# A change to a kernel

A Trainium2 kernel in raw Bass. Each change is traced through the code before it is run; then its result is given, and at the end why.

## The kernel

This version passes the check below. Parts that the changes do not touch are left out, as marked.

~~~python
from contextlib import ExitStack
import concourse.bass as bass
from concourse import mybir
F32 = mybir.dt.float32
F32R = mybir.dt.float32r
BF16 = mybir.dt.bfloat16
I32 = mybir.dt.int32
ALU = mybir.AluOpType
ACT = mybir.ActivationFunctionType
AX = mybir.AxisListType
P = 128
B = 8
N = 1024
F = 64
E = 64
NT = N // P
BP = B // 2
BF = B * F
HALF = N // 2
# ... lines 20 to 53 left out
def program(nc, x_nat, x_tr, adj_tr, h_nat, h_tr, consts, weights, w01, w2, emb_bias, out):
    ctx = ExitStack()
    with ctx:
        def sb(name, shape, dt=F32):
            return ctx.enter_context(nc.sbuf_tensor(name, shape, dt))
        stage_sems = []
        def sem(name):
            stage_sems.append(nc.alloc_semaphore(name))
            return stage_sems[-1]
# ... lines 63 to 66 left out
        PS = ctx.enter_context(nc.psum_tensor("PS", [P, 8, 512], F32))
        ADJH = sb("ADJH", [P, NT, N], F32R)
        ADJL = sb("ADJL", [P, NT, N], F32R)
# ... lines 70 to 91 left out
        def tile(t):
            return slice(t * P, (t + 1) * P)
# ... lines 94 to 157 left out
        RAW = arena[:, 3 * SLOT:4 * SLOT].rearrange("p (r n) -> p r n", n=N)
        EX = feature_major(0)
        ET = arena[:, SLOT:2 * SLOT].rearrange("p (t q c) -> p t q c", t=NT, q=BP)
        maskT = arena[:, 4 * SLOT:4 * SLOT + N]
        limT = arena[:, 4 * SLOT + N:4 * SLOT + 2 * N]
        eff = arena[:, 4 * SLOT + 2 * N:4 * SLOT + 2 * N + NT * E]
        P1 = arena[:, 4 * SLOT + 2 * N + NT * E:4 * SLOT + 3 * N].rearrange("p (t e) -> p t e", e=E)
        LOT, HIT = (arena[:, 4 * SLOT + 3 * N + i * NT * (ROUNDS + 1):4 * SLOT + 3 * N + (i + 1) * NT * (ROUNDS + 1)]
                    for i in range(2))
        hN = arena[:, 4 * SLOT + 3 * N:4 * SLOT + 3 * N + NT * E].rearrange("p (t e) -> p t e", e=E)
        limN = arena[:, 4 * SLOT + 3 * N + NT * E:5 * SLOT].rearrange("p (t e) -> p t e", e=E)
# ... lines 169 to 197 left out
        consts_in, weights_in, xT_in, x_in, hT_in, hN_in, one_ready = (
            sem(s) for s in ("consts_in", "weights_in", "xT_in", "x_in", "hT_in", "hN_in", "one_ready"))
        adj_in = [sem(f"adj_in{i}") for i in range(4)]
        adjh_ready, adjl_ready, rest_seen, rest_ready, xwh_ready = (
            sem(s) for s in ("adjh_ready", "adjl_ready", "rest_seen", "rest_ready", "xwh_ready"))
        h_ready, h_out, xw_ready, xw_out = sem("h_ready"), sem("h_out"), sem("xw_ready"), sem("xw_out")
        hT_ready, hT_outA, hT_outD = sem("hT_ready"), sem("hT_outA"), sem("hT_outD")
        mask_ready = sem("mask_ready")
        s_ready, s_copied, s_out, ex_max, ex_done = sem("s_ready"), sem("s_copied"), sem("s_out"), sem("ex_max"), sem("ex_done")
        hg_ready, hg_out = sem("hg_ready"), sem("hg_out")
        ind_ready, ind_scale, ind_out = sem("ind_ready"), sem("ind_scale"), sem("ind_out")
        et_ready, et_outA, et_outD = sem("et_ready"), sem("et_outA"), sem("et_outD")
        rz_ready, agg_ready, agg_out, aex_done, he_ready = (
            sem(s) for s in ("rz_ready", "agg_ready", "agg_out", "aex_done", "he_ready"))
        heT_ready, heT_out, fce_ready, the_done, se_ready, sm_ready, seB_ready, seB_out = (
            sem(s) for s in ("heT_ready", "heT_out", "fce_ready", "the_done", "se_ready", "sm_ready", "seB_ready", "seB_out"))
        zero_set, dstep, degT_ready, kq_ready, first_ready, sl = (
            sem(s) for s in ("zero_set", "dstep", "degT_ready", "kq_ready", "first_ready", "sl"))
        dn = [0]
        with nc.Block() as block:
            @block.sync
            def _(sp):
                for q in range(BP):
                    sp.dma_start(XT[:, q, :], x_tr[q * P:(q + 1) * P, :]).then_inc(xT_in, 16)
                for t in range(NT):
                    if t >= 4:
                        sp.wait_ge(adjl_ready, t - 3)
                    sp.dma_start(RAW[:, t % 4, :], adj_tr[t * P:(t + 1) * P, :]).then_inc(adj_in[t % 4], 16)
# ... lines 226 to 238 left out
            def _(act):
# ... lines 240 to 244 left out
                def split_adj(t):
                    act.wait_ge(adj_in[t % 4], 16 * (t // 4 + 1))
                    act.activation(ADJH[:, t, :], RAW[:, t % 4, :], ACT.Copy).then_inc(adjh_ready, 1)
                for t in range(NT):
                    act.wait_ge(h_ready, t + 1)
                    act.activation(HP[:, t, :], PS[:, (2 * t) % 4, :], ACT.Copy, bias=1.0).then_inc(h_out, 1)
                    act.wait_ge(xw_ready, t + 1)
                    act.activation(XWH[:, t, :], PS[:, (2 * t + 1) % 4, :], ACT.Copy).then_inc(xwh_ready, 1)
                for q in range(BP):
                    act.wait_ge(hT_ready, 2 * q + 1)
                    act.activation(HT[:, q, 0:HALF], PS[:, 4 + (2 * q) % 4, :], ACT.Copy).then_inc(hT_outA, 1)
                    split_adj(q)
                for q in range(BP):
                    for half in range(2):
                        u = 2 * q + half
                        act.wait_ge(s_ready, u + 1)
                        act.activation(EX[:, q, half * HALF:(half + 1) * HALF], PS[:, 4 + u % 4, :],
                                       ACT.Copy).then_inc(s_copied, 1)
# ... lines 263 to 272 left out
                act.activation(HM[:, :, 0:B], PS[:, 0, 0:NT * B].rearrange("p (t b) -> p t b", b=B),
                               ACT.Copy, scale=0.5).then_inc(hg_out, 1)
                def industry_out(t):
                    act.wait_ge(ind_scale, t + 1)
                    act.activation(IND[:, t, :], PS[:, 2 + t % 2, :], ACT.Copy, bias=1.0,
                                   scale=rdg[:, t:t + 1]).then_inc(ind_out, 1)
                for q in range(BP):
                    act.wait_ge(et_ready, q + 1)
                    act.activation(ET[:, 0:4, q, :], PS[:, 4 + 2 * (q % 2), :].rearrange("p (t c) -> p t c", c=P),
                                   ACT.Copy).then_inc(et_outA, 1)
                act.wait_ge(agg_ready, 1)
                act.wait_ge(rz_ready, 1)
                for q in range(BP):
                    for par in range(2):
                        r = slice(64 * par, 64 * par + 64)
                        ins = act.activation(AG[r, q, :], PS[r, 4, q * P + 64 * par:q * P + 64 * par + 64],
                                             ACT.Copy, scale=rZ[r, q:q + 1])
# ... lines 290 to 295 left out
                act.activation(HET[:, :, :], PS[:, 5, 0:2 * P].rearrange("p (a c) -> p a c", c=P),
                               ACT.Copy).then_inc(heT_out, 1)
# ... lines 298 to 304 left out
                act.activation(SEB[:, :, :], PS[:, 5, :].rearrange("p (b e) -> p b e", e=E), ACT.Copy).then_inc(seB_out, 1)
# ... lines 306 to 308 left out
            def _(dve):
# ... lines 310 to 325 left out
                for q in range(BP):
                    dve.wait_ge(hT_ready, 2 * q + 2)
                    dve.tensor_copy(HT[:, q, HALF:N], PS[:, 4 + (2 * q + 1) % 4, :]).then_inc(hT_outD, 1)
# ... lines 329 to 526 left out
        NST = arena[:, 4 * SLOT + 3 * N + BF:4 * SLOT + 3 * N + BF + ROUND].rearrange("p (c n) -> p c n", n=P)
# ... lines 528 to 538 left out
        fold_ready, agh_ready, agl_ready, agn_ready, hph_ready, hpl_ready = (
            sem(s) for s in ("fold_ready", "agh_ready", "agl_ready", "agn_ready", "hph_ready", "hpl_ready"))
        ns_half, ns_ready, r_ready, nt_ready, nst_out, est_ready, sT_ready, self_ready, nsg_ready, selg_ready, small_ready = (
            sem(s) for s in ("ns_half", "ns_ready", "r_ready", "nt_ready", "nst_out", "est_ready", "sT_ready", "self_ready",
                             "nsg_ready", "selg_ready", "small_ready"))
        ts_ready, lg_ready, thh_ready, xc_ready, be_ready, cc_ready, gath_ready, m_ready, z_ready, e_ready, t_ready, w_ready = (
            sem(s) for s in ("ts_ready", "lg_ready", "thh_ready", "xc_ready", "be_ready", "cc_ready", "gath_ready", "m_ready",
                             "z_ready", "e_ready", "t_ready", "w_ready"))
        acc_done, acc_out, rn_ready, g_done = (sem(s) for s in ("acc_done", "acc_out", "rn_ready", "g_done"))
# ... lines 548 to 557 left out
        with nc.Block() as block:
            @block.sync
            def _(sp):
                sp.dma_start(XN.rearrange("p t (b f) -> p t b f", f=F),
                             x_nat.rearrange("(t p) b f -> p t b f", p=P)).then_inc(x_in, 16)
                sp.wait_ge(x_in, 16)
# ... lines 564 to 715 left out
            def _(act):
                first = first_rounds(act)
                def high(t):
                    act.activation(HPH[:, t, :], HP[:, t, :], ACT.Copy).then_inc(hph_ready, 1)
                def edges_out(dst, done):
                    act.activation(dst[:, :, :], PS[:, 6, 0:ROUND].rearrange("p (c n) -> p c n", n=P), ACT.Copy).then_inc(done, 1)
                def nodes_copy():
                    act.activation(NSG[:, :, :], NSF[:, :, :], ACT.Copy).then_inc(nsg_ready, 1)
                def tanh():
                    act.activation(TH[:, :, :], TS[:, :, 0:B], ACT.Tanh).then_inc(thh_ready, 1)
                def sigmoid():
                    act.activation(BE[:, :, :], TH[:, :, :], ACT.Copy, scale=0.5, bias=0.5).then_inc(be_ready, 1)
# ... lines 728 to 730 left out
                act.activation(AGS[:, :], PS[:, 7, :], ACT.Copy).then_inc(agh_ready, 1)
                high(0)
                act.wait_ge(agl_ready, 1)
                act.activation(AGM1[:, :], bits(AGS[:, :]), ACT.Copy, scale=-1.0).then_inc(agn_ready, 1)
# ... lines 735 to 745 left out
                for t in range(NT):
                    with act.Fori(first[t], first[t + 1]) as j:
# ... lines 748 to 752 left out
                        act.activation(NST[:, :, :], PS[:, 6, 0:ROUND].rearrange("p (c n) -> p c n", n=P), ACT.Copy).then_inc(nst_out, 1)
# ... lines 754 to 772 left out
                    act.activation(GN[:, t, :], PS[:, 4, :], ACT.Copy)
                    act.activation(ZS[:, t, :], PS[:, 7, ZN_AT:ZN_AT + B], ACT.Copy).then_inc(acc_out, 1)
# ... lines 775 to 804 left out
        th_diff, gT_r, iT_r, gT_o, iT_o, fc_ready, tn_done, av_done, kap_ready, gx_ready, kap_scaled, ig_scaled, ig_ready = (
            sem(s) for s in ("th_diff", "gT_r", "iT_r", "gT_o", "iT_o", "fc_ready", "tn_done", "av_done", "kap_ready",
                             "gx_ready", "kap_scaled", "ig_scaled", "ig_ready"))
        xr_ready, x1_centredP, x1_centredD, x1_doneP, x1_doneD = (
            sem(s) for s in ("xr_ready", "x1_centredP", "x1_centredD", "x1_doneP", "x1_doneD"))
# ... lines 810 to 812 left out
        with nc.Block() as block:
# ... lines 814 to 866 left out
            def _(act):
                def features_out(q):
                    for ready, dst, bank, done in ((gT_r, q % 2, 0, gT_o), (iT_r, 2 + q % 2, 2, iT_o)):
# ... lines 870 to 872 left out
                        act.activation(FT[:, dst, :], PS[:, bank:bank + 2, :].rearrange("p a c -> p (a c)"), ACT.Copy,
# ... lines 874 to 925 left out
                        turn(b // 2 + 1)
                    if b >= 1:
                        score(b - 1)
                score(B - 1)
        free_semaphores()
        X1T = feature_major(0)
        VH = rounded("VH", 5 * SLOT, [P, NT, BF])
        VL = rounded("VL", 6 * SLOT, [P, NT, BF])
        AV = node_major(1)
        KT = [arena[:, 4 * SLOT + i * N:4 * SLOT + (i + 1) * N] for i in range(2)]
        QT = [arena[:, 4 * SLOT + (2 + i) * N:4 * SLOT + (3 + i) * N] for i in range(2)]
        RING = 4
        EF = [arena[:, at * SLOT + j * N:at * SLOT + (j + 1) * N] for at in (2, 5) for j in range(4)]
        OT = [arena[:, 6 * SLOT + i * N:6 * SLOT + (i + 1) * N] for i in range(2)]
        PAIRS = BP * NT
        SMALLS = [arena[:, 6 * SLOT + 2 * N + i * 2 * PAIRS:6 * SLOT + 2 * N + (i + 1) * 2 * PAIRS].rearrange("p (i a) -> p i a", a=2)
                  for i in range(3)]
        NMX, ZZ, RZ = SMALLS
        AVN = arena[:, 6 * SLOT + 3 * N:6 * SLOT + 3 * N + RING * 2 * F].rearrange("p (r a f) -> p r a f", a=2, f=F)
        xT1_ready, xT1_outA, xT1_outD, v_ready, v_h, v_out, av1_ready, av1_outA, av1_outD = (
            sem(s) for s in ("xT1_ready", "xT1_outA", "xT1_outD", "v_ready", "v_h", "v_out", "av1_ready", "av1_outA", "av1_outD"))
        k_ready, k_out, q_ready, q_out, s1_ready, max_ready, p_ready = (
            sem(s) for s in ("k_ready", "k_out", "q_ready", "q_out", "s1_ready", "max_ready", "p_ready"))
        rz1_ready, avn_ready, pv_done, o_copied, oT_ready, o_out, centred, centredD, x2_done, x2_doneD = (
            sem(s) for s in ("rz1_ready", "avn_ready", "pv_done", "o_copied", "oT_ready", "o_out",
                             "centred", "centredD", "x2_done", "x2_doneD"))
        LAG = 2
        fills = [("K", 0), ("Q", 0)]
        for i in range(PAIRS):
            fills += [("S", 2 * i), ("S", 2 * i + 1)]
            if i % NT == 2 and i // NT + 1 < BP:
                fills.append(("K", i // NT + 1))
            if i % NT == 4 and i // NT + 1 < BP:
                fills.append(("Q", i // NT + 1))
            if i % NT == 3 and i // NT >= 1:
                fills.append(("T", i // NT - 1))
        fills.append(("T", BP - 1))
        def banks(kind, i):
            at = 2 * (fills.index((kind, i)) % 3)
            return PS[:, at:at + 2, :]
# ... lines 966 to 977 stand in the diff
            def _(pe):
                rest = pe.value_load(has_rest[0:1, 0:1], min_val=0, max_val=1)
                for t in range(NT):
                    if t >= 4:
                        pe.wait_ge(xT1_outD if t % 2 else xT1_outA, (t - 4) // 2 + 1)
                    for q in range(BP):
                        ins = pe.transpose(PS[:, t % 4, tile(q)], X1[:, t, tile(q)], ident)
                    ins.then_inc(xT1_ready, 1)
                pe.wait_ge(xT1_outA, 4)
                pe.wait_ge(xT1_outD, 4)
                for t in range(NT):
                    if t >= 2:
                        pe.wait_ge(v_out, t - 1)
                    for q in range(BP):
                        ins = pe.matmul(PS[:, 4 + t % 2, tile(q)], X1T[:, q, tile(t)], wt(W_V, P), start=True, stop=True)
                    ins.then_inc(v_ready, 1)
                for t in range(NT):
                    if t >= 2:
                        pe.wait_ge(av1_outD if t % 2 else av1_outA, t // 2)
                    adjacent(pe, rest, t, PS[:, 6 + t % 2, :], lambda m: VH[:, m, :], lambda m: VL[:, m, :],
                             None if t else (v_h, v_out, 0)).then_inc(av1_ready, 1)
                def banks_free(kind, i):
                    at = fills.index((kind, i))
                    if at >= 3:
                        was, j = fills[at - 3]
                        pe.wait_ge({"K": k_out, "Q": q_out, "S": p_ready, "T": o_out}[was], j + 1)
                def project(kind, q, at, ready):
                    banks_free(kind, q)
                    for half in range(2):
                        ins = pe.matmul(banks(kind, q)[:, half, :], wt(at, P), X1T[:, q, half * HALF:(half + 1) * HALF],
                                        start=True, stop=True)
                    ins.then_inc(ready, 1)
                def scores(i):
                    q, m = i // NT, i % NT
                    if m == 0:
                        pe.wait_ge(k_out, q + 1)
                        pe.wait_ge(q_out, q + 1)
                    for half in range(2):
                        c = slice(half * HALF, (half + 1) * HALF)
                        for par in range(2):
                            if half == 0:
                                banks_free("S", 2 * i + par)
                            r = slice(64 * par, 64 * par + 64)
                            ins = pe.matmul(banks("S", 2 * i + par)[:, half, :], KT[q % 2][r, tile(m)], QT[q % 2][r, c],
                                            start=True, stop=True)
                            if half == 1:
                                ins.then_inc(s1_ready, 1)
                def values(i):
                    q, m = i // NT, i % NT
                    pe.wait_ge(avn_ready, i + 1)
                    if m == 0:
                        if q >= 1:
                            pe.wait_ge(o_copied, q)
                        else:
                            pe.wait_ge(av1_outA, 4)
                            pe.wait_ge(av1_outD, 4)
                    for half in range(2):
                        c = slice(half * HALF, (half + 1) * HALF)
                        for par in range(2):
                            r = slice(64 * par, 64 * par + 64)
                            ins = pe.matmul(PS[r, 6 + half, :], AVN[:, i % RING, par, :], EF[2 * (i % RING) + par][:, c],
                                            start=(m == 0), stop=(m == NT - 1), skip_group_check=True)
                    ins.then_inc(pv_done, 1)
                def turn_back(q):
                    banks_free("T", q)
                    pe.wait_ge(o_copied, q + 1)
                    back = banks("T", q)
                    for t in range(NT):
                        ins = pe.transpose(back[:, t // 4, (t % 4) * P:(t % 4 + 1) * P], OT[q % 2][:, tile(t)], ident)
                    ins.then_inc(oT_ready, 1)
                project("K", 0, W_K, k_ready)
                project("Q", 0, W_Q, q_ready)
                for i in range(PAIRS + LAG):
                    q, m = i // NT, i % NT
                    if i < PAIRS:
                        scores(i)
                        if m == 2 and q + 1 < BP:
                            project("K", q + 1, W_K, k_ready)
                        if m == 4 and q + 1 < BP:
                            project("Q", q + 1, W_Q, q_ready)
                    if i >= LAG:
                        values(i - LAG)
# ... lines 1060 to 1065 stand in the diff
                    act.wait_ge(xT1_ready, t + 1)
                    act.activation(X1T[:, :, tile(t)], PS[:, t % 4, :].rearrange("p (q c) -> p q c", c=P), ACT.Copy).then_inc(xT1_outA, 1)
                for t in range(NT):
                    act.wait_ge(v_ready, t + 1)
                    act.activation(VH[:, t, :], PS[:, 4 + t % 2, :], ACT.Copy).then_inc(v_h, 1)
                for t in range(0, NT, 2):
                    act.wait_ge(av1_ready, t + 1)
                    act.activation(AV[:, t, :], PS[:, 6, :], ACT.Copy).then_inc(av1_outA, 1)
                def projected(kind, q, ready, dst, at, done):
                    act.wait_ge(ready, q + 1)
                    if q >= 2:
                        act.wait_ge(s1_ready, 2 * NT * (q - 1))
                    act.activation(dst[q % 2], banks(kind, q).rearrange("p a c -> p (a c)"), ACT.Identity,
                                   bias=wt(at, 1)).then_inc(done, 1)
                def sums_out(q):
                    act.wait_ge(pv_done, NT * (q + 1))
                    if q >= 2:
                        act.wait_ge(oT_ready, q - 1)
                    act.activation(OT[q % 2], PS[:, 6:8, :].rearrange("p a c -> p (a c)"), ACT.Copy).then_inc(o_copied, 1)
                act.wait_ge(av1_ready, NT)
                projected("K", 0, k_ready, KT, W_BK, k_out)
                projected("Q", 0, q_ready, QT, W_BQ, q_out)
                for i in range(PAIRS):
                    q, m = i // NT, i % NT
                    if m == LAG and q >= 1:
                        sums_out(q - 1)
                    if i >= RING:
                        act.wait_ge(pv_done, i - RING + 1)
                    for par in range(2):
                        act.wait_ge(max_ready, 2 * i + par + 1)
                        act.activation(EF[2 * (i % RING) + par], banks("S", 2 * i + par).rearrange("p a c -> p (a c)"), ACT.Exp,
                                       bias=NMX[:, i, par:par + 1], accum_out=ZZ[:, i, par:par + 1]).then_inc(p_ready, 1)
                    if m == 2 and q + 1 < BP:
                        projected("K", q + 1, k_ready, KT, W_BK, k_out)
# ... lines 1100 to 1105 stand in the diff
                    q, m = i // NT, i % NT
                    if i == 0:
                        pool.wait_ge(av1_outA, 4)
                        pool.wait_ge(av1_outD, 4)
                    pool.wait_ge(rz1_ready, i + 1)
                    if i >= RING:
                        pool.wait_ge(pv_done, i - RING + 1)
                    pool.tensor_tensor(AVN[:, i % RING, :, :], groups(AV[:, m, tile(q)]), spread(RZ[:, i, :]),
                                       ALU.mult).then_inc(avn_ready, 1)
                def apply_norm(q, k):
                    half, x = k % 2, X1[:, (k % 2) * 4:(k % 2) * 4 + 4, tile(q)]
                    centre, scale = norm_apply(pool, x, 2 * NT * q + 8 * half, 4, 2)
                    if k == 0:
                        norm_rstd(pool, 2 * NT, 2 * NT * q, BP + q + 1)
                    if k < 2:
                        pool.wait_ge(ln_var, BP + q + 1)
                        centre().then_inc(centred, 1)
                    else:
                        pool.wait_ge(ln_rstd, BP + q + 1)
                        pool.wait_ge(centred, 2 * q + 1 + (half if q < BP - 1 else 0))
                        scale().then_inc(x2_done, 1)
                for i in range(PAIRS):
                    q, m = i // NT, i % NT
                    scaled_values(i)
                    if q >= 2 and 2 <= m < 6:
                        apply_norm(q - 2, m - 2)
                for k in range(4):
                    apply_norm(BP - 2, k)
                apply_norm(BP - 1, 0)
                apply_norm(BP - 1, 2)
            @block.vector
            def _(dve):
                for t in range(1, NT, 2):
                    dve.wait_ge(xT1_ready, t + 1)
                    dve.tensor_copy(X1T[:, :, tile(t)], PS[:, t % 4, :].rearrange("p (q c) -> p q c", c=P)).then_inc(xT1_outD, 1)
                for t in range(NT):
                    dve.wait_ge(v_h, t + 1)
                    dve.tensor_tensor(VL[:, t, :], PS[:, 4 + t % 2, :], bits(VH[:, t, :]), ALU.subtract).then_inc(v_out, 1)
                for t in range(1, NT, 2):
                    dve.wait_ge(av1_ready, t + 1)
                    dve.tensor_copy(AV[:, t, :], PS[:, 7, :]).then_inc(av1_outD, 1)
# ... lines 1147 to 1159 left out
                    if i < PAIRS:
                        for par in range(2):
                            dve.wait_ge(s1_ready, 2 * i + par + 1)
                            dve.tensor_reduce(NMX[:, i, par:par + 1], banks("S", 2 * i + par), AX.XY, ALU.max,
                                              negate=True).then_inc(max_ready, 1)
                    if i >= 1:
                        dve.wait_ge(p_ready, 2 * i)
                        dve.reciprocal(RZ[:, i - 1, :], ZZ[:, i - 1, :]).then_inc(rz1_ready, 1)
                    if i < PAIRS and q >= 1:
                        if m == 4:
                            residual(q - 1)
                        if m >= 5:
                            statistics(q - 1, m - 5)
                    if q >= 2:
                        if m == 0:
                            statistics(q - 2, 3)
                        if m == 1:
                            norm_pair(q - 2)
                norm_pair(BP - 2)
                residual(BP - 1)
                for part in range(4):
                    statistics(BP - 1, part)
                norm_pair(BP - 1)
                centre, scale = norm_apply(dve, X1[:, 4:8, tile(BP - 1)], 2 * NT * (BP - 1) + 8, 4, 2)
                centre().then_inc(centredD, 1)
                dve.wait_ge(centredD, 1)
                dve.wait_ge(ln_rstd, 2 * BP)
                scale().then_inc(x2_doneD, 1)
        X2 = node_major(3)
        XA = node_major(4)
        X3 = node_major(3)
        XX = sb("XX", [P, B, 2, F])
        ZH = rounded("ZH", 5 * SLOT, [P, NT, BF])
        ZL = rounded("ZL", 6 * SLOT, [P, NT, BF])
        AH = rounded("AH", 0, [P, NT, BF])
        AL = rounded("AL", SLOT, [P, NT, BF])
        GH = rounded("GH", 5 * SLOT, [P, BP, N])
        GL = rounded("GL", 6 * SLOT, [P, BP, N])
        WH = rounded("WH", 2 * SLOT, [P, 2, D * F])
        WL = rounded("WL", 2 * SLOT + 2 * D * F, [P, 2, D * F])
        KH = rounded("KH", 0, [P, 2, B, P])
# ... lines 1201 to 1209 stand in the diff
            sem(s) for s in ("kT_ready", "k_h", "k_l", "y_ready", "acc_step", "sy_ready", "yp_step", "x3_sum"))
        shift_ready, x3_done, n_h, n_l = (sem(s) for s in ("shift_ready", "x3_done", "n_h", "n_l"))
        xx_ready = sem("xx_ready")
        DH = 8
        DV = 5
        DA = DH - DV
        UNITS = 2 * BP
        SYS = 8
        SY = sb("SY", [P, SYS, 2 * F])
        YP = [AGBD[:, :, :].rearrange("p b f -> p (b f)"), sb("YP", [P, BF])[:, :]]
        NORMS = [(0, 2), (2, 2), (4, 2), (6, 1), (7, 1)]
        rounds = [(0, None)]
        for t in range(NT):
            rounds += [(t, j) for j in range(4)] + ([(t + 1, None)] if t + 1 < NT else []) + [(t, j) for j in range(4, UNITS)]
        def pair_of_banks(t, j):
            at = 2 * (rounds.index((t, j)) % 4)
            return slice(at, at + 2)
        def unit(t, j):
            return UNITS * t + j
        def yp_steps(n):
            g, i = n // (2 * DA), n % (2 * DA)
            return (2 * DA - 1) * g + max(i, 1)
# ... lines 1232 to 1238 stand in the diff
                pool.tensor_copy(WH[:, 0, :], W01F).then_inc(wh_ready, 1)
                pool.wait_ge(wh_ready, 2)
                for k, w in ((0, W01F), (1, W2F)):
                    pool.tensor_tensor(WL[:, k, :], w, bits(WH[:, k, :]), ALU.subtract).then_inc(wl_ready, 1)
                def init(t):
                    pool.wait_ge(xx_ready, 2 * t + 2)
                    pool.tensor_tensor(groups(X3[:, t, :]), groups(X2[:, t, :]),
                                       BO[:, t:t + 1, :].broadcast_to([P, B, F]), ALU.add).then_inc(x3_init, 1)
                def add_scaled(t, q):
                    acc = YP[t % 2][:, tile(q)]
                    for i in range(1, 2 * DA):
                        n = 2 * DA * (BP * t + q) + i
                        pool.wait_ge(sy_ready, n + 1)
                        if i == 1:
                            if t >= 2:
                                pool.wait_ge(x3_sum, t - 1)
                            ins = pool.tensor_tensor(acc, SY[:, (n - 1) % SYS, :], SY[:, n % SYS, :], ALU.add)
                        else:
                            pool.wait_ge(yp_step, yp_steps(n - 1))
                            ins = pool.tensor_tensor(acc, acc, SY[:, n % SYS, :], ALU.add)
                        ins.then_inc(yp_step, 1)
                def combine(t):
                    pool.wait_ge(acc_step, DV * unit(t + 1, 0))
                    pool.wait_ge(yp_step, yp_steps(2 * DA * BP * (t + 1) - 1))
                    pool.tensor_tensor(X3[:, t, :], X3[:, t, :], YP[t % 2], ALU.add).then_inc(x3_sum, 1)
                def scales(i):
                    first, n = NORMS[i]
                    g = slice(B * first, B * (first + n))
# ... lines 1267 to 1273 stand in the diff
                        add_scaled(t, q)
                        if q == 1:
                            for i, (first, n) in enumerate(NORMS):
                                if first + n == t:
                                    scales(i)
                        if q == 2 and t + 1 < NT:
                            init(t + 1)
                    combine(t)
                scales(len(NORMS) - 1)
            @block.scalar
# ... lines 1284 to 1291 stand in the diff
                    act.wait_ge(a1_out, t + 1)
                    act.activation(AH[:, t, :], XA[:, t, :], ACT.Copy).then_inc(a_h, 1)
                def inputs(t):
                    if t >= 1:
                        act.wait_ge(kT_ready, t)
                    act.activation(XX[:, :, 0, :], groups(X2[:, t, :]), ACT.Copy).then_inc(xx_ready, 1)
                    act.activation(XX[:, :, 1, :], groups(XA[:, t, :]), ACT.Copy).then_inc(xx_ready, 1)
                inputs(0)
                for i in range(2 * BP):
                    act.wait_ge(a2_ready, i + 1)
                    act.activation(GH[:, i // 2, (i % 2) * HALF:(i % 2 + 1) * HALF], PS[:, 2 + i % 2, :], ACT.Copy,
                                   scale=2.0).then_inc(g_h, 1)
                def turned(t):
                    at = pair_of_banks(t, None).start
                    act.wait_ge(kT_ready, t + 1)
                    if t >= 2:
                        act.wait_ge(y_ready, unit(t - 1, 0))
                    for h in range(2):
                        act.activation(KH[:, t % 2, 4 * h:4 * h + 4, :], PS[:, at + h, :].rearrange("p (b c) -> p b c", c=P),
                                       ACT.Copy).then_inc(k_h, 1)
                    if t + 1 < NT:
                        inputs(t + 1)
                def scaled(t, j):
                    u = unit(t, j)
                    act.wait_ge(acc_step, DV * (u + 1))
                    for d in range(DV, DH):
                        n = DA * u + d - DV
                        if n >= SYS:
                            act.wait_ge(yp_step, yp_steps(n - SYS))
                        e = W_EMB + t * D + (j % 2) * DH + d
                        act.activation(groups(SY[:, n % SYS, :]), PS[:, pair_of_banks(t, j), d * F:(d + 1) * F], ACT.Copy,
                                       scale=WT[:, e:e + 1]).then_inc(sy_ready, 1)
                def apply_norm(i, k, n):
                    act.wait_ge(shift_ready, i + 1)
                    for g in range(B * NORMS[i][0] + k, B * NORMS[i][0] + k + n):
                        x = X3[:, g // B, (g % B) * F:(g % B + 1) * F]
                        act.activation(x, x, ACT.Identity, bias=LN_B[:, g:g + 1], scale=LN_Y[:, g:g + 1]).then_inc(x3_done, 1)
                def next_high(t):
                    act.wait_ge(x3_done, B * (t + 1))
                    act.activation(NH[:, t, :], X3[:, t, :], ACT.Copy).then_inc(n_h, 1)
                for t, j in rounds:
                    if j is None:
                        turned(t)
                    else:
                        scaled(t, j)
                        for i in range(3):
                            k = unit(t, j) - (16 * i + 22)
                            if 0 <= k < 8:
                                apply_norm(i, 2 * k, 2)
                            if k in (4, 8):
                                next_high(2 * i + k // 4 - 1)
                apply_norm(3, 0, B)
                next_high(6)
                apply_norm(4, 0, B)
                next_high(7)
            @block.vector
            def _(dve):
                for t in range(NT):
# ... lines 1350 to 1356 stand in the diff
                for i in range(2 * BP):
                    dve.wait_ge(g_h, i + 1)
                    c = slice((i % 2) * HALF, (i % 2 + 1) * HALF)
                    dve.scalar_tensor_tensor(GL[:, i // 2, c], PS[:, 2 + i % 2, :], 2.0, bits(GH[:, i // 2, c]),
                                             ALU.mult, ALU.subtract).then_inc(g_l, 1)
                def low_parts(t):
                    at = pair_of_banks(t, None).start
                    for h in range(2):
                        dve.wait_ge(k_h, 2 * t + h + 1)
                        dve.tensor_tensor(KL[:, t % 2, 4 * h:4 * h + 4, :], PS[:, at + h, :].rearrange("p (b c) -> p b c", c=P),
                                          bits(KH[:, t % 2, 4 * h:4 * h + 4, :]), ALU.subtract).then_inc(k_l, 1)
                def accumulate(t, j):
                    u, q, dh = unit(t, j), j // 2, j % 2
                    acc = groups(X3[:, t, tile(q)])
                    if j == 0:
                        dve.wait_ge(x3_init, t + 1)
                    dve.wait_ge(y_ready, u + 1)
                    for d in range(DV):
                        e = W_EMB + t * D + dh * DH + d
                        if dh or d:
                            dve.wait_ge(acc_step, DV * u + d)
                        dve.scalar_tensor_tensor(acc, PS[:, pair_of_banks(t, j), d * F:(d + 1) * F], WT[:, e:e + 1], acc,
                                                 ALU.mult, ALU.add).then_inc(acc_step, 1)
                def statistics(t):
                    dve.wait_ge(x3_sum, t + 1)
                    norm_stats(dve, lambda i: X3[:, t, (i - B * t) * F:(i - B * t + 1) * F], range(B * t, B * t + B))
                def scales(i):
                    first, n = NORMS[i]
                    norm_scales(dve, B * n, B * first, -0.5)
                def next_low(t):
                    dve.wait_ge(n_h, t + 1)
                    dve.tensor_tensor(NL[:, t, :], X3[:, t, :], bits(NH[:, t, :]), ALU.subtract).then_inc(n_l, 1)
                for t, j in rounds:
                    if j is None:
                        low_parts(t)
                        continue
                    accumulate(t, j)
                    if t >= 1 and j == 1:
                        statistics(t - 1)
                    if j == 2:
                        for i, (first, n) in enumerate(NORMS):
                            if first + n == t:
                                scales(i)
                    for i in range(3):
                        k = unit(t, j) - (16 * i + 22)
                        if k in (6, 9):
                            next_low(2 * i + k // 3 - 2)
                statistics(NT - 1)
                scales(len(NORMS) - 1)
                next_low(6)
                next_low(7)
# ... lines 1408 to 1417 stand in the diff
                    adjacent(pe, rest, t, PS[:, t % 2, :], lambda m: ZH[:, m, :], lambda m: ZL[:, m, :],
                             None if t else (z_h, z_l, 0)).then_inc(a1_ready, 1)
                for i in range(2 * BP):
                    q, c = i // 2, slice((i % 2) * HALF, (i % 2 + 1) * HALF)
                    acc = PS[:, 2 + i % 2, :]
                    if i >= 2:
                        pe.wait_ge(g_l, i - 1)
                    for m in range(NT):
                        if i == 0:
                            pe.wait_ge(a_h, m + 1)
                        pe.matmul(acc, AH[:, m, tile(q)], ADJH[:, m, c], start=(m == 0), stop=False, skip_group_check=True)
                    with pe.If(rest > 0):
                        for m in range(NT):
                            pe.matmul(acc, AH[:, m, tile(q)], ADJL[:, m, c], start=False, stop=False, skip_group_check=True)
                    for m in range(NT):
                        if i == 0:
# ... lines 1434 to 1440 stand in the diff
                    if i < 4:
                        return
                    was_t, was_j = rounds[i - 4]
                    if was_j is None:
                        pe.wait_ge(k_l, 2 * was_t + 2)
                    else:
                        pe.wait_ge(sy_ready, DA * (unit(was_t, was_j) + 1))
                def turn(t):
                    at = pair_of_banks(t, None).start
                    banks_free(t, None)
                    pe.wait_ge(xx_ready, 2 * t + 2)
                    for b in range(B):
                        ins = pe.transpose(PS[:, at + b // 4, tile(b % 4)], XX[:, b, :, :].rearrange("p k f -> p (k f)"), ident)
                    ins.then_inc(kT_ready, 1)
                def products(t, j):
                    q, dh, r = j // 2, j % 2, t % 2
                    at = pair_of_banks(t, j).start
                    c = slice(dh * DH * F, (dh + 1) * DH * F)
                    banks_free(t, j)
                    pe.wait_ge(k_l, 2 * t + q // 2 + 1)
                    for par in range(2):
                        b, acc = 2 * q + par, PS[:, at + par, :]
                        pe.matmul(acc, KH[:, r, b, :], WH[:, 0, c], start=True, stop=False, skip_group_check=True)
                        pe.matmul(acc, KH[:, r, b, :], WL[:, 0, c], start=False, stop=False, skip_group_check=True)
                        pe.matmul(acc, KL[:, r, b, :], WH[:, 0, c], start=False, stop=False, skip_group_check=True)
                    if t == 0 and dh == 0:
                        pe.wait_ge(g_l, 2 * q + 1)
                    if t == 4 and j == 0:
                        pe.wait_ge(g_l, 2 * BP)
                    for g, w in ((GH, WH), (GH, WL), (GL, WH)):
                        for par in range(2):
                            rows = slice(F * par, F * par + F)
                            ins = pe.matmul(PS[:, at + par, :], g[rows, q, tile(t)], w[rows, 1, c],
                                            start=False, stop=(g is GL), skip_group_check=True)
                    ins.then_inc(y_ready, 1)
                for t, j in rounds:
                    if j is None:
                        turn(t)
                    else:
                        products(t, j)
        LT = feature_major(5)
        X4 = node_major(2)
        lt_ready, lt_out, z_r, z1_h, z1_l, z2_out, x4_centredP, x4_centredD, x4_doneP, x4_doneD, stored = (
            sem(s) for s in ("lt_ready", "lt_out", "z_r", "z1_h", "z1_l", "z2_out", "x4_centredP", "x4_centredD",
                             "x4_doneP", "x4_doneD", "stored"))
        NB = 2 * BP
        with nc.Block() as block:
            @block.sync
            def _(sp):
                for b in range(B):
                    sp.wait_ge(x4_doneP, b // 2 + 1)
                    sp.wait_ge(x4_doneD, b // 2 + 1)
                    sp.dma_start(out[b].rearrange("(t p) f -> p t f", p=P), X4[:, :, b * F:(b + 1) * F]).then_inc(stored, 16)
                sp.wait_ge(stored, 16 * B)
# ... lines 1495 to 1533 left out
            def _(act):
                def lt_copy(u):
                    act.wait_ge(lt_ready, 2 * u + 2)
                    act.activation(LT[:, u % 4, :], PS[:, 2 * (u % 2):2 * (u % 2) + 2, :].rearrange("p a c -> p (a c)"),
                                   ACT.Copy).then_inc(lt_out, 1)
# ... lines 1539 to 1576 left out
def kernel(**inputs):
# ... lines 1578 to 1619 left out
    arrays = {
        "in_x_nat": np.ascontiguousarray(a["x"].transpose(1, 0, 2)),
        "in_x_tr": np.ascontiguousarray(a["x"].transpose(0, 2, 1)).reshape(B * F, N),
# ... lines 1623 to 1633 left out
    out = nc.dram_tensor("out_0", (B, N, F), F32, kind="ExternalOutput").ap()
# ... lines 1635 to 1637 left out
~~~

## The check

Each version is built for the chip and then run in the instruction-level simulator with its race detector on. The run must end, and the outputs must be finite and agree with the reference within bounds. A version can fail by a data race, a semaphore race, a deadlock, NaN or inf, wrong values, a read of memory that it has not written, or a refusal by the build. The simulator fills memory that was never written with NaN and refuses most reads of bytes that still belong to an earlier tile.

## Change 1, to the kernel above

~~~diff
--- before.py
+++ after.py
@@ -966,12 +966,13 @@
         W01F = arena[:, SLOT:SLOT + D * F]
         W2F = arena[:, SLOT + D * F:SLOT + 2 * D * F]
         EB = arena[0:D, SLOT + 2 * D * F:SLOT + 2 * D * F + N + F]
-        w_in = sem("w_in")
+        BO = sb("BO", [P, NT, F])
+        w_in, eb_in, bo_ready, bo_out = (sem(s) for s in ("w_in", "eb_in", "bo_ready", "bo_out"))
         with nc.Block() as block:
             @block.sync
             def _(sp):
                 sp.wait_ge(avn_ready, PAIRS)
-                sp.dma_start(EB, emb_bias).then_inc(w_in, 16)
+                sp.dma_start(EB, emb_bias).then_inc(eb_in, 16)
                 sp.dma_start(W2F, w2).then_inc(w_in, 16)
                 sp.dma_start(W01F, w01).then_inc(w_in, 16)
             @block.tensor
@@ -1060,6 +1061,11 @@
                     if i < PAIRS and m == 3 and q >= 1:
                         turn_back(q - 1)
                 turn_back(BP - 1)
+                pe.wait_ge(eb_in, 16)
+                pe.wait_ge(o_copied, BP)
+                for t in range(NT):
+                    ins = pe.matmul(PS[:, 7, t * F:(t + 1) * F], EB[:, tile(t)], EB[:, N:N + F], start=True, stop=True)
+                ins.then_inc(bo_ready, 1)
             @block.scalar
             def _(act):
                 for t in range(0, NT, 2):
@@ -1100,6 +1106,8 @@
                     if m == 4 and q + 1 < BP:
                         projected("Q", q + 1, q_ready, QT, W_BQ, q_out)
                 sums_out(BP - 1)
+                act.wait_ge(bo_ready, 1)
+                act.activation(BO[:, :, :], PS[:, 7, :].rearrange("p (t f) -> p t f", f=F), ACT.Copy).then_inc(bo_out, 1)
             @block.gpsimd
             def _(pool):
                 def scaled_values(i):
@@ -1201,9 +1209,7 @@
         KL = rounded("KL", 2 * B * P, [P, 2, B, P])
         NH = rounded("NH", 4 * SLOT, [P, NT, BF])
         NL = rounded("NL", SLOT, [P, NT, BF])
-        BO = sb("BO", [P, NT, F])[:, :, :]
-        w_diff, wh_ready, wl_ready, bo_ready, bo_out, x3_init = (
-            sem(s) for s in ("w_diff", "wh_ready", "wl_ready", "bo_ready", "bo_out", "x3_init"))
+        w_diff, wh_ready, wl_ready, x3_init = (sem(s) for s in ("w_diff", "wh_ready", "wl_ready", "x3_init"))
         z_h, z_l, a1_ready, a1_out, a_h, a_l, a2_ready, g_h, g_l = (
             sem(s) for s in ("z_h", "z_l", "a1_ready", "a1_out", "a_h", "a_l", "a2_ready", "g_h", "g_l"))
         kT_ready, k_h, k_l, y_ready, acc_step, sy_ready, yp_step, x3_sum = (
@@ -1232,7 +1238,7 @@
         with nc.Block() as block:
             @block.gpsimd
             def _(pool):
-                pool.wait_ge(w_in, 48)
+                pool.wait_ge(w_in, 32)
                 pool.tensor_tensor(W01F[0:F, :], W01F[0:F, :], W2F[0:F, :], ALU.subtract).then_inc(w_diff, 1)
                 pool.tensor_copy(WH[:, 1, :], W2F).then_inc(wh_ready, 1)
                 pool.wait_ge(w_diff, 1)
@@ -1267,7 +1273,6 @@
                     norm_rstd(pool, B * n, B * first, 2 * BP + i + 1)
                     pool.wait_ge(ln_rstd, 2 * BP + i + 1)
                     pool.tensor_tensor(LN_B[:, g], LN_M[:, g], LN_Y[:, g], ALU.mult).then_inc(shift_ready, 1)
-                pool.wait_ge(bo_out, 1)
                 init(0)
                 for t in range(NT):
                     for q in range(BP):
@@ -1284,8 +1289,6 @@
             def _(act):
                 for t in range(NT):
                     act.activation(ZH[:, t, :], X2[:, t, :], ACT.Copy).then_inc(z_h, 1)
-                act.wait_ge(bo_ready, 1)
-                act.activation(BO[:, :, :], PS[:, 7, :].rearrange("p (t f) -> p t f", f=F), ACT.Copy).then_inc(bo_out, 1)
                 for t in range(NT):
                     act.wait_ge(a1_ready, t + 1)
                     act.activation(XA[:, t, :], PS[:, t % 2, :], ACT.Copy).then_inc(a1_out, 1)
@@ -1350,7 +1353,6 @@
                     dve.wait_ge(z_h, t + 1)
                     dve.tensor_tensor(ZL[:, t, :], X2[:, t, :], bits(ZH[:, t, :]), ALU.subtract).then_inc(z_l, 1)
                 dve.wait_ge(wl_ready, 2)
-                dve.wait_ge(bo_ready, 1)
                 for t in range(NT):
                     dve.wait_ge(a_h, t + 1)
                     dve.tensor_tensor(AL[:, t, :], XA[:, t, :], bits(AH[:, t, :]), ALU.subtract).then_inc(a_l, 1)
@@ -1408,10 +1410,6 @@
             @block.tensor
             def _(pe):
                 rest = pe.value_load(has_rest[0:1, 0:1], min_val=0, max_val=1)
-                pe.wait_ge(w_in, 48)
-                for t in range(NT):
-                    ins = pe.matmul(PS[:, 7, t * F:(t + 1) * F], EB[:, tile(t)], EB[:, N:N + F], start=True, stop=True)
-                ins.then_inc(bo_ready, 1)
                 for t in range(NT):
                     if t >= 2:
                         pe.wait_ge(a1_out, t - 1)
@@ -1434,7 +1432,6 @@
                             pe.wait_ge(a_l, m + 1)
                         ins = pe.matmul(acc, AL[:, m, tile(q)], ADJH[:, m, c], start=False, stop=(m == NT - 1), skip_group_check=True)
                     ins.then_inc(a2_ready, 1)
-                pe.wait_ge(bo_out, 1)
                 pe.wait_ge(wl_ready, 2)
                 def banks_free(t, j):
                     i = rounds.index((t, j))
~~~

### Trace

1. The hunks in order.
- Setup: `BO = sb("BO", [P, NT, F])` moves up one stage. `eb_in, bo_ready, bo_out` are allocated beside `w_in`. The EB DMA increments `eb_in`; the W2F and W01F DMAs still increment `w_in`.
- Tensor, attention block: after `turn_back(BP - 1)` it waits `eb_in` 16 and `o_copied` BP, runs 8 matmuls into bank 7, and increments `bo_ready`.
- Scalar, attention block: after `sums_out(BP - 1)` it waits `bo_ready` 1, copies bank 7 to BO, and increments `bo_out`.
- Next stage: the old BO line and the two old semaphores go.
- Pool: `w_in` 48 becomes 32, and the `bo_out` wait before `init(0)` goes.
- Scalar: the `bo_ready` wait and BO copy go.
- Vector: the `bo_ready` wait before AL goes.
- Tensor: the `w_in` 48 wait with the 8 matmuls goes, and so does the `bo_out` wait.

2. Is every name bound before use? BO, EB and the four semaphores are bound before the attention block opens. `BO` was an access pattern and is now a tensor handle. Its uses are `BO[:, :, :]` and `BO[:, t:t+1, :].broadcast_to(...)`; both index first and so yield access patterns. The tensor is 8*64*4 = 2048 bytes per partition before and after, and both versions hold it until the context ends. Only the order of allocation moves. One extra semaphore, `eb_in`, is live against the 256 on the core, of which some are reserved; the printed names of these two stages and the last come to well under 100.

3. Semaphore totals. `w_in` now gets two DMAs, 32 in all, and the only printed waiter asks for 32, so both must be complete. `eb_in` gets one DMA and its waiter asks for the full 16. No partial count of mixed DMAs can meet either wait. No `free_semaphores()` stands between the attention block and the next one (the lines around `X2 = node_major(3)` are all printed), so `w_in` keeps its value over the boundary while the weight DMAs may still be in flight.

4. Does the EB DMA land on live bytes? With SLOT = NT*BF = 4096 and D = 2*DH = 16, W01F is SLOT..SLOT+1024, W2F runs to SLOT+2048, and EB to SLOT+2048+1088 = SLOT+3136, all in slot 1. The tenant is `AV = node_major(1)`. Its writers signal `av1_outA`/`av1_outD`, and its reader is the pool multiply that increments `avn_ready`. The DMA waits `avn_ready` 32 = PAIRS, after the last read. AVN and OT lie in slot 6 and EF in slots 2 and 5. Nothing in this stage's printed lines touches slot 1 after that.

5. Can the new waits form a cycle? `avn_ready` 32 needs pool trip 31, which needs `pv_done` 28 and `rz1_ready` 32. Those come from values(27) and exp 31, both earlier in the tensor and scalar programs than the new lines. Then EB loads and `eb_in` reaches 16. `o_copied` 4 comes from `sums_out(3)`, which needs `pv_done` 32 and `oT_ready` 2, the latter from turn_back(1). Tensor already needs `o_copied` 4 in `turn_back(3)`. Scalar then waits for `bo_ready`, which tensor gives without needing anything further from scalar. The chain is acyclic.

6. Bank 7 before the new matmuls. Values write `PS[r, 6 + half, :]`, banks 6 and 7; the last read is `sums_out(3)` over `PS[:, 6:8, :]`, which increments `o_copied` to 4. The matmuls wait for exactly that. Vector's earlier read of bank 7 into AV is covered by the `av1_outD` 4 wait in values(0). The rotation `2 * (index % 3)` gives starts 0, 2, 4, so turn_back, residual and the scores stay in banks 0 to 5. No engine meets tensor or scalar in bank 7.

7. Values in bank 7. Trip t=0 writes columns 0..63, t=3 192..255, t=7 448..511. Each is start=True, stop=True; the Trainium skill's PSUM page says a first matmul clears bits over the bank and not data, so the earlier columns survive, and none accumulates later. Operands are EB[0:16, 128 columns] and EB[0:16, 1024:1088], float32 in SBUF, both from partition 0: K=16, M=128, N=64. Columns 0..1087 are all covered by the DMA. Matmuls complete in program order, so one increment on the last is sufficient for the scalar read.

8. With `bo_out` unwaited, what orders BO's write before pool's `init(0)` read? They sit in different Blocks. A boundary that did not wait for completed compute would leave other accesses bare too: scalar opens the next block with `ZH <- X2[:, t, :]` with no wait on `x2_done` or `x2_doneD`, although pool and vector wrote X2 last. The race detector accepted that cross-engine read, so the boundary orders completed engine work. BO's copy is engine work issued inside the first Block, hence ordered. The DMAs need their own waits: EB's is consumed inside the block, the weights' by pool.

9. Is AL safe without the vector `bo_ready` wait? AL = slot 1 covers W01F, W2F and EB. `dve.wait_ge(wl_ready, 2)` remains, and `wl_ready` 2 follows both weight subtractions, after `w_in` 32 and all reads of the weights. EB's readers are the tensor matmuls of the previous block, and its DMA was awaited there. The overwrite is closed.

10. Other orderings carried by removed waits. Tensor's `w_in` wait served EB only; WH and WL reads come after `wl_ready` 2, still present. Tensor's `bo_out` wait guarded bank 7, which rounds[3] = (0, 2) takes as banks 6 and 7; the BO read is now in the earlier block. Did it also guard banks 0 to 3? Turn(0) takes banks 0,1: all eight XA reads precede `a_h` 8, which the i=0 projection waited for. Products(0, 0) takes banks 2,3 after `k_l` 1, which vector issues after its last GL read; scalar's GH reads precede `g_h`, on which GL waits. Neither relied on `bo_out`.

11. Pool's `init(0)` overwrites X2[:, 0, :] as X3. Could the lost `bo_out` wait have protected the ZL read? It followed ZH on scalar but no ZL. The remaining `xx_ready` 2 follows `a1_ready` 8 and scalar's own reads of X2. The `adjacent` call takes `z_l`, so ZL reads precede `a1_ready`; its body is left out. The old wait carried no part of this order.

12. No fault appears. The riskiest new access is pool's BO read across the Block boundary, closed by the boundary ordering that the unguarded `ZH` read of X2 shows; next is bank 7, closed by `pe.wait_ge(o_copied, BP)`. The forecast is that the version passes.

Verdict before the run: it passes the check (chance of passing: 93 in 100).

### Result

The version passed the check. It also gave the right result on a Trainium2 chip.

## Why change 1 passed

A near version failed with a semaphore race:

~~~text
SemaphoreRace: PE (I-5050) waits for semaphore $129 w_in >= 16, which can be met by SP (I-4287) (incremented it to 16) and also by SP (I-4289) (incremented it to 48): on hardware the wait may pass after either.
~~~

From that version to this one:

~~~diff
--- before.py
+++ after.py
@@ -968,10 +968,10 @@
         EB = arena[0:D, SLOT + 2 * D * F:SLOT + 2 * D * F + N + F]
         BO = sb("BO", [P, NT, F])
-        w_in, bo_ready, bo_out = (sem(s) for s in ("w_in", "bo_ready", "bo_out"))
+        w_in, eb_in, bo_ready, bo_out = (sem(s) for s in ("w_in", "eb_in", "bo_ready", "bo_out"))
         with nc.Block() as block:
             @block.sync
             def _(sp):
                 sp.wait_ge(avn_ready, PAIRS)
-                sp.dma_start(EB, emb_bias).then_inc(w_in, 16)
+                sp.dma_start(EB, emb_bias).then_inc(eb_in, 16)
                 sp.dma_start(W2F, w2).then_inc(w_in, 16)
                 sp.dma_start(W01F, w01).then_inc(w_in, 16)
@@ -1062,5 +1062,5 @@
                         turn_back(q - 1)
                 turn_back(BP - 1)
-                pe.wait_ge(w_in, 16)
+                pe.wait_ge(eb_in, 16)
                 pe.wait_ge(o_copied, BP)
                 for t in range(NT):
@@ -1239,5 +1239,5 @@
             @block.gpsimd
             def _(pool):
-                pool.wait_ge(w_in, 48)
+                pool.wait_ge(w_in, 32)
                 pool.tensor_tensor(W01F[0:F, :], W01F[0:F, :], W2F[0:F, :], ALU.subtract).then_inc(w_diff, 1)
                 pool.tensor_copy(WH[:, 1, :], W2F).then_inc(wh_ready, 1)
~~~

The easiest thing to break was the early read of EB. Tensor now needs only the first of three loads that sync issues back to back, while W2F and W01F may still be in flight. This version gives EB its own semaphore: `sp.dma_start(EB, emb_bias).then_inc(eb_in, 16)` is the only increment of `eb_in`, so `pe.wait_ge(eb_in, 16)` can be met only by the whole EB load. `w_in` keeps two loads, and pool's `pool.wait_ge(w_in, 32)` asks for their full sum.

The near version kept all three loads on `w_in` and waited `pe.wait_ge(w_in, 16)`. The message says that the wait can be met by SP (I-4287), which brought the value to 16, and also by SP (I-4289), which brought it to 48. These are likely the EB load and the last weight load. The DMA skill page gives the reason: a load's engines finish independently, so increments of different loads on one semaphore can add up to 16 before EB has landed. The old wait for 48 was a full sum and had no such gap.

The move itself holds too. `sp.wait_ge(avn_ready, PAIRS)` keeps EB off live AV bytes, and `pe.wait_ge(o_copied, BP)` keeps the matmuls off bank 7 until the sums are copied out.

The trace in hindsight. The forecast was right. Step 3 decided it: one load on `eb_in`, two on `w_in`, each wait a full sum. Steps 4 and 6 close the reused slot and bank 7. Step 8 inferred from the unguarded read of X2 in passing code that a Block boundary orders engine work; the pass agrees for BO in the simulator, and the chip run gave the right result, which does not by itself prove the ordering. Step 11 rested on the left-out body of `adjacent`, and step 7 on the unprinted shape of `emb_bias` and on D = 16 inferred from DH; the pass supports all three.

To carry over. When a change makes one consumer wait for only the first of several DMA loads that share a semaphore and may be in flight together, check that this load has a semaphore of its own and that the remaining waits ask for the full sum of the loads left on theirs.
